# A change to a kernel

A Trainium2 kernel in raw Bass. Each change is traced through the code before it is run; then its result is given, and at the end why.

## The inputs

From the reference program:

~~~python
kernel_name = 'mk_conv_seq_d4_conv_nchw512_24daa1'
~~~

The reference program's inputs, by name, type and shape:

~~~text
x: float32 [2, 512, 32, 32]
L0_conv_bn1_g: float32 [512]
L0_conv_bn1_b: float32 [512]
L0_conv_bn2_g: float32 [512]
L0_conv_bn2_b: float32 [512]
L0_conv_qw: float32 [8, 64, 64]
L0_conv_kw: float32 [8, 64, 64]
L0_conv_vw: float32 [8, 64, 64]
L0_conv_out_w: float32 [512, 512]
L0_conv_out_b: float32 [512]
L0_conv_off_dw_w: float32 [64, 1, 6, 6]
L0_conv_off_dw_b: float32 [64]
L0_conv_off_pw_w: float32 [2, 64]
L0_conv_cpb_w1: float32 [2, 128]
L0_conv_cpb_b1: float32 [128]
L0_conv_cpb_w2: float32 [128, 128]
L0_conv_cpb_b2: float32 [128]
L0_conv_cpb_w3: float32 [128, 1]
L0_conv_cpb_b3: float32 [1]
L0_conv_mlp_w1: float32 [2048, 512]
L0_conv_mlp_b1: float32 [2048]
L0_conv_mlp_w2: float32 [512, 2048]
L0_conv_mlp_b2: float32 [512]
L1_conv_dw_w: float32 [256, 1, 3, 3]
L1_conv_dw_b: float32 [256]
L1_conv_pw_w: float32 [512, 256, 1, 1]
L1_conv_pw_b: float32 [512]
L1_conv_off_w: float32 [18, 512, 3, 3]
L1_conv_off_b: float32 [18]
L1_conv_dc_w: float32 [512, 512, 3, 3]
L1_conv_dc_b: float32 [512]
L1_conv_ln_g: float32 [512]
L1_conv_ln_b: float32 [512]
L1_conv_a_dw_w: float32 [256, 1, 3, 3]
L1_conv_a_dw_b: float32 [256]
L1_conv_a_pw_w: float32 [512, 256, 1, 1]
L1_conv_a_pw_b: float32 [512]
L2_conv_wq: float32 [64, 512]
L2_conv_bq: float32 [64]
L2_conv_wk: float32 [64, 512]
L2_conv_bk: float32 [64]
L2_conv_wv: float32 [512, 512]
L2_conv_bv: float32 [512]
L2_conv_gamma: float32 [1]
L3_conv_gn_scale: float32 [512]
L3_conv_gn_bias: float32 [512]
L3_conv_W_qkv: float32 [512, 1536]
L3_conv_b_qkv: float32 [1536]
L3_conv_W_out: float32 [512, 512]
L3_conv_b_out: float32 [512]
~~~

## The kernel

This version passes the check below. Parts that the changes do not touch are left out, as marked.

~~~python
from contextlib import ExitStack
import itertools
import math
import numpy as np
import concourse.bass as bass
from concourse import mybir
F32 = mybir.dt.float32
F32R = mybir.dt.float32r
BF16 = mybir.dt.bfloat16
I32 = mybir.dt.int32
U32 = mybir.dt.uint32
ALU = mybir.AluOpType
ACT = mybir.ActivationFunctionType
AX = mybir.AxisListType
P = 128
B, C, H, W = 2, 512, 32, 32
HW = H * W
TOK = B * HW
CT = C // P
NF = 512
NT = TOK // NF
GROUPS, DH = 8, 64
PAIRS = CT * B
NJ = 64
KPI = 16
HID = 4 * C
class Scope:
    used, held = [], ExitStack()
    def __init__(self, nc, stack, tag):
        self.nc, self.stack, self.tag = nc, stack, tag
    def sb(self, name, shape, dt=F32, side=None):
        return self.stack.enter_context(self.nc.sbuf_tensor(f"{self.tag}_{name}", shape, dt, side=side))
    def ps(self, name, shape):
        return self.stack.enter_context(self.nc.psum_tensor(f"{self.tag}_{name}", shape, F32))
    def sem(self, name):
        sem = Scope.held.enter_context(self.nc.semaphore(f"{self.tag}_{name}"))
        Scope.used.append(sem)
        return sem
# ... lines 39 to 44 left out
def layer0_sampling(nc, d, g):
    with ExitStack() as stack:
        s = Scope(nc, stack, "smp")
        Q, KBD, VBD, POS, PX, W1P = g["Q"], g["KBD"], g["VBD"], g["POS"], g["POSX"], g["W1P"]
        vec, ident = g["vec"], g["ident"]
        V = g["V"]
# ... lines 51 to 54 left out
        PR = H + 4
        QP = s.sb("qpad", [P, PAIRS * PR + 4, 4, W // 4 + 1])
        s1 = s.sb("s1", [P, CT])
        OFF = s.sb("off", [P, PAIRS * 9, 8])
# ... lines 59 to 64 left out
        KV = OFF[:].rearrange("p a x -> p (a x)")[:, 0:PAIRS * NJ].rearrange("p (a j) -> p a j", j=NJ)
# ... lines 66 to 71 left out
        pq = s.ps("pq", [P, 4, NF])
        pt = s.ps("pt", [P, 2, 4, P])
        pk = s.ps("pk", [P, PAIRS, NJ])
        po = s.ps("po", [P, NF])
        x_in = [s.sem(f"x_in{t}") for t in range(CT)]
        small_in, qw_in, w_in = s.sem("small_in"), s.sem("qw_in"), s.sem("w_in")
# ... lines 78 to 80 left out
        q_mm, q_ready, qp_ready = s.sem("q_mm"), s.sem("q_ready"), s.sem("qp_ready")
# ... lines 82 to 85 left out
        xt_mm, xt_ready = s.sem("xt_mm"), s.sem("xt_ready")
        kv_mm, kv_ready, k_mm, kbd_ready, v_mm, vbd_ready = (s.sem("kv_mm"), s.sem("kv_ready"), s.sem("k_mm"),
# ... lines 88 to 103 left out
        def _(sp):
# ... lines 105 to 111 left out
            for gh in range(2):
                rows = slice(gh * DH, gh * DH + DH)
# ... lines 114 to 118 left out
            for gh in range(2):
                rows = slice(gh * DH, gh * DH + DH)
# ... lines 121 to 134 left out
        def _(pool):
# ... lines 136 to 140 left out
            last = H + 1 + (PAIRS - 1) * PR
            rows = QP[:].rearrange("p h f i -> p h (f i)")
# ... lines 143 to 207 left out
        def _(act):
# ... lines 209 to 216 left out
            act.activation(OFG.rearrange("p (a j) -> p a j", j=NJ),
                           OFF[:].rearrange("p (a y) x -> p a (y x)", y=9)[:, :, 0:NJ], ACT.Gelu,
                           bias=V("off_dw_b")).then_inc(gelu_done, 1)
# ... lines 220 to 246 left out
        def _(v):
# ... lines 248 to 254 left out
            def queries(t):
                for n in range(NT):
                    b, half = divmod(n, 2)
                    row = (t * B + b) * PR + 1 + half * (NF // W)
                    v.wait_ge(q_ready, t * NT + n + 1)
                    columns = Q[:, t, n * NF:(n + 1) * NF].rearrange("p (h i f) -> p h f i", f=4, i=W // 4)
                    v.tensor_copy(QP[:, row:row + NF // W, 1:4, 0:W // 4], columns[:, :, 0:3, :]).then_inc(qp_ready, 1)
                    v.tensor_copy(QP[:, row:row + NF // W, 0, 1:W // 4 + 1], columns[:, :, 3, :]).then_inc(qp_ready, 1)
# ... lines 263 to 388 left out
def layer0_bias(nc, d, g):
    with ExitStack() as stack:
        s = Scope(nc, stack, "cpb")
        POS, POSX, W1P, V = g["POS"], g["POSX"], g["W1P"], g["V"]
# ... lines 393 to 398 left out
        RING = 8
# ... lines 400 to 408 left out
        w_in, split, win_zero, win_ready = s.sem("w_in"), s.sem("split"), s.sem("win_zero"), s.sem("win_ready")
# ... lines 410 to 437 left out
        def spread(eng, group, half):
            rows = NF // W
# ... lines 440 to 502 left out
        def _(pe):
            def layer1(quad):
                half, j, _ = quad_of(quad)
                for r in range(4):
                    rows = slice(32 * r, 32 * r + 32)
# ... lines 508 to 632 left out
def layer0_attention(nc, d, g):
    with ExitStack() as stack:
        s = Scope(nc, stack, "att")
        Q, KBD, VBD, AO, ident = g["Q"], g["KBD"], g["VBD"], g["AO"], g["ident"]
        NC = HW // P
# ... lines 638 to 640 left out
        AT = s.sb("at", [P, 2, HW])
        MX, SU = s.sb("mx", [P, 2, NC * 2]), s.sb("su", [P, 2, NC * 2])
        ps = s.ps("ps", [P, 2, NC, P])
        pa = s.ps("pa", [P, NC, P])
# ... lines 645 to 648 left out
        at_mm, at_ready, pv_mm, out_ready = s.sem("at_mm"), s.sem("at_ready"), s.sem("pv_mm"), s.sem("out_ready")
# ... lines 650 to 725 left out
        def _(act):
# ... lines 727 to 729 left out
            def outputs(a):
                for n in range(2):
                    act.wait_ge(pv_mm, 2 * a + n + 1)
                    act.copy(af[:, a * HW + n * NF:a * HW + (n + 1) * NF], pv[:, n, :]).then_inc(out_ready, 1)
# ... lines 734 to 746 left out
def layer0_mlp(nc, d, g):
    with ExitStack() as stack:
        s = Scope(nc, stack, "mlp")
        X, AO, WO, W1, W2, V = g["X"], g["AO"], g["WO"], g["W1"], g["W2"], g["V"]
        HT = HID // P
        RING = 6
# ... lines 753 to 759 left out
        ZERO = s.sb("zero", [P, C // 2])
        blank, borders = s.sem("blank"), s.sem("borders")
        py = s.ps("py", [P, CT, NF])
# ... lines 763 to 781 left out
        def _(sp):
            sp.wait_ge(blank, 1)
            HP = H + 4
# ... lines 785 to 796 left out
        def _(pe):
# ... lines 798 to 816 left out
            def first(n, m):
# ... lines 818 to 945 left out
def layer1(nc, d, g):
    with ExitStack() as stack:
        s = Scope(nc, stack, "dc")
        X, GATE, V, ident, WX = g["X"], g["GATE"], g["V"], g["ident"], g["X_AS_WEIGHTS"]
        HP = H + 4
        TAPS, K2 = 9, 2
        CHUNKS = HW // P
        S = NT * TAPS * 4
        SLOTS, GR, YR = 3, 5, 4
# ... lines 955 to 959 left out
        DH = s.sb("dh", [P, CT, TOK], F32R)
# ... lines 961 to 970 left out
        ONE, LJ = s.sb("one", [P, P], F32R), s.sb("lj", [P, C])
# ... lines 972 to 974 left out
        RS = s.sb("rs", [P, CT, B])
        OF = s.sb("of", [P, NF])
        OT = s.sb("ot", [P, NT, 18, 4])
        A = {n: s.sb(n, [P, S]) for n in ("py", "px", "fy", "fx", "gy", "gx")}
# ... lines 979 to 984 left out
        LM, LR, LN = (s.sb("lm", [P, NT, 4, 2]), s.sb("lr", [P, NT, 4]), s.sb("ln", [P, NT, 4]))
        py = s.ps("py4", [P, CT, NF])
        pn = s.ps("pn", [P, CT, NF])
# ... lines 988 to 994 left out
        in_a, w_in, grid_in, dcb_in = s.sem("in_a"), s.sem("w_in"), s.sem("grid_in"), s.sem("dcb_in")
# ... lines 996 to 1003 left out
        at, pooled, pool_dw, gate_mm, ga_ready, gsum, gate = (s.sem("at"), s.sem("pooled"), s.sem("pool_dw"),
# ... lines 1005 to 1011 left out
        part, sampled = s.sem("part"), s.sem("sampled")
        l_mean, l_var, l_std, l_rstd, l_shift, normed = (s.sem("l_mean"), s.sem("l_var"), s.sem("l_std"), s.sem("l_rstd"),
                                                         s.sem("l_shift"), s.sem("normed"))
        n_mm, sig, d_whole, gated, x_back, x_ready = (s.sem("n_mm"), s.sem("sig"), s.sem("d_whole"), s.sem("gated"),
                                                      [s.sem(f"x_back{n}") for n in range(NT)], s.sem("x_ready"))
# ... lines 1017 to 1022 left out
        def _(sp):
# ... lines 1024 to 1038 left out
            for i, (tap, b) in enumerate(ORDER):
                if tap >= SLOTS:
                    sp.wait_ge(sampled, (PLACE[tap - SLOTS, b] + 1) * CHUNKS)
                pixels = table[tap % SLOTS][b].rearrange("(y x) c -> y x c", x=HP)
# ... lines 1043 to 1092 left out
        def _(pe):
# ... lines 1094 to 1096 left out
            for half in range(2):
                for tap in range(TAPS):
                    ky, kx = divmod(tap, 3)
# ... lines 1100 to 1117 left out
            for k in range(CT):
                for tap in range(TAPS):
                    ky, kx = divmod(tap, 3)
# ... lines 1121 to 1138 left out
            for i, (tap, b) in enumerate(ORDER):
                pe.wait_ge(wh_ready, tap + 1)
                pe.wait_ge(wl_ready, tap + 1)
                for c in range(CHUNKS):
                    j = i * CHUNKS + c
                    pixels = slice(b * HW + c * P, b * HW + (c + 1) * P)
# ... lines 1145 to 1170 left out
        def _(act):
# ... lines 1172 to 1227 left out
            def deviations(n):
                act.activation(LR[:, n, :], LM[:, n, :, 1], ACT.Sqrt, scale=1.0 / C, bias=V("eps5")).then_inc(l_std, 1)
                act.wait_ge(l_shift, n + 1)
                for q in range(4):
                    act.activation(ACC[:, n * 4 + q, :], ACC[:, n * 4 + q, :], ACT.Identity, scale=LR[:, n, q:q + 1],
                                   bias=LN[:, n, q:q + 1]).then_inc(normed, 1)
# ... lines 1234 to 1263 left out
        def _(v):
            v.wait_ge(edged, 2)
            for i, (b, t) in enumerate(HALVES[:-1]):
                v.wait_ge(xp_ready, i + 1)
                o = DW[:, t, b * HW:(b + 1) * HW].rearrange("p (h w) -> p h w", h=H)
                for tap in range(TAPS):
                    ky, kx = divmod(tap, 3)
# ... lines 1271 to 1323 left out
            for a, name in enumerate("yx"):
                v.tensor_copy(A["f" + name][:], IY[:, a, :]).then_inc(at, 1)
            n += 2
            v.wait_ge(at, n)
            for name in "yx":
                v.tensor_tensor(A["g" + name][:], A["f" + name][:], A["p" + name][:], ALU.is_gt).then_inc(at, 1)
            n += 2
            v.wait_ge(at, n)
            for name in "yx":
                v.tensor_tensor(A["f" + name][:], A["f" + name][:], A["g" + name][:], ALU.subtract).then_inc(at, 1)
            n += 2
            v.wait_ge(at, n)
            for name in "yx":
                v.tensor_tensor(A["p" + name][:], A["p" + name][:], A["f" + name][:], ALU.subtract).then_inc(at, 1)
            v.scalar_tensor_tensor(A["fy"][:], A["fy"][:], float(HP), A["fx"][:], ALU.mult, ALU.add).then_inc(at, 1)
            n += 3
            v.wait_ge(at, n)
            v.tensor_tensor(A["fy"][:], A["fy"][:], GRID[:, 2, :], ALU.add).then_inc(at, 1)
            for name in "yx":
                v.tensor_scalar(A["g" + name][:], A["p" + name][:], -1.0, 1.0, ALU.mult, ALU.add).then_inc(at, 1)
            n += 3
            v.wait_ge(at, n)
            v.tensor_copy(IDX[:, 0, :], A["fy"][:]).then_inc(at, 1)
            v.tensor_scalar(IDX[:, 1, :], A["fy"][:], float(HP), None, ALU.add).then_inc(at, 1)
            n += 2
            v.wait_ge(at, n)
            v.sem_inc(idx_ready, 1)
            for k, (ny, nx) in enumerate((("gy", "gx"), ("gy", "px"), ("py", "gx"), ("py", "px"))):
                v.tensor_tensor(WT[:, k, :], A[ny][:], A[nx][:], ALU.mult).then_inc(at, 1)
            n += 4
            v.wait_ge(at, n)
# ... lines 1355 to 1361 left out
            def sample(u, tap, b, c):
# ... lines 1363 to 1366 left out
                for k in range(4):
                    if k:
                        v.wait_ge(part, u * 3 + k)
                    v.scalar_tensor_tensor(o, G[:, u % GR, k // 2, (k % 2) * C:(k % 2 + 1) * C], WT[:, k, col:col + 1],
                                           DCB[:] if tap == 0 and k == 0 else o, ALU.mult, ALU.add
                                           ).then_inc(part if k < 3 else sampled, 1)
            def shifts(n):
                v.wait_ge(l_std, n + 1)
                v.reciprocal(LR[:, n, :], LR[:, n, :]).then_inc(l_rstd, 1)
# ... lines 1376 to 1381 left out
            def output(n, m):
                cols = slice(n * NF, (n + 1) * NF)
                if m == 0:
                    v.wait_ge(x_back[n], 16)
                    v.wait_ge(gate, 1)
                v.wait_ge(gated, n * CT + m + 1)
                v.scalar_tensor_tensor(X[:, m, cols], OUT[:, m, :], GATE[:, m, n // 2:n // 2 + 1], X[:, m, cols],
                                       ALU.add, ALU.mult).then_inc(x_ready, 1)
            for i, (tap, b) in enumerate(ORDER):
                for c in range(CHUNKS):
# ... lines 1392 to 1398 left out
                    if i == len(ORDER) - 2:
                        (gated_part if c % 2 == 0 else output)(0, c // 2)
                    elif i == len(ORDER) - 1:
                        if c < CT:
                            gated_part(1, c)
                        if 0 < c <= CT:
                            output(1, c - 1)
            for m in range(CT):
                gated_part(2, m)
            for m in range(CT):
                output(2, m)
            shifts(3)
            for m in range(CT):
                gated_part(3, m)
            for m in range(CT):
                output(3, m)
def layer2(nc, d, g):
    with ExitStack() as stack:
        s = Scope(nc, stack, "lin")
# ... lines 1418 to 1485 stand in the diff
                    if i >= 2:
                        pe.wait_ge(xt_a if i % 2 == 0 else xt_v, i // 2)
                    for k in range(CT):
# ... lines 1489 to 1632 stand in the diff
        X, V = g["X"], g["V"]
        qk_parts, v_heads = g["qk_parts"], g["v_heads"]
        NC, HEADS, RING = HW // P, C // DH, 4
        BV, AVG = g["B_V"], g["GROUP_AVG"]
        HH, HL = s.sb("hh", [P, CT, TOK], F32R), s.sb("hl", [P, CT, TOK], F32R)
        WQH, WQL, WVH, WVL = g["W_PARTS"]
        FULL = s.sb("full", [P, CT, NF])
        ST = s.sb("st", [P, CT, NT, 6])
        MV, GM = s.sb("mv", [P, CT, B, 2]), s.sb("gm", [P, CT, B, 2])
        DV, RS, SH = s.sb("dv", [P, CT, B]), s.sb("rs", [P, CT, B]), s.sb("sh", [P, CT, B])
        R1, R2 = s.sb("r1", [P, RING, NF], F32R), s.sb("r2", [P, RING, NF], F32R)
        VE = s.sb("ve", [P, RING, C])
        pg = s.ps("pg", [P, 2, NF])
        pq = s.ps("pq", [P, RING, NF])
        pv = s.ps("pv", [P, 2, C])
        stats, mv_ready, avg_mm, step = (s.sem(n) for n in ("stats", "mv_ready", "avg_mm", "step"))
        std, full, hh_ready, hl_ready, qk_mm, r1_ready, r2_ready = (s.sem(n) for n in ("std", "full", "hh_ready", "hl_ready", "qk_mm", "r1_ready", "r2_ready"))
        v_mm, v_ready, x_out = s.sem("v_mm"), s.sem("v_ready"), s.sem("x_out")
# ... lines 1651 to 1656 left out
        def _(sp):
            sp.dma_start(g["x_dram"], X[:].rearrange("p t n -> p (t n)")).then_inc(x_out, 16)
# ... lines 1659 to 1678 left out
        def _(pe):
# ... lines 1680 to 1699 left out
            with pe.Fori(0, NT) as n:
                col = bass.ds(n * NF, NF)
                for m in range(2 * CT):
# ... lines 1703 to 1707 left out
                    mm.then_inc(qk_mm, 1)
        @block.scalar
        def _(act):
            act.wait_ge(step, 4)
            act.activation(RS[:], DV[:], ACT.Sqrt, bias=V("eps6")).then_inc(std, 1)
            act.wait_ge(step, 8)
            for i in range(NT * CT):
# ... lines 1715 to 1717 left out
                act.activation(FULL[:, m, :], X[:, m, n * NF:(n + 1) * NF], ACT.Identity,
                               bias=SH[:, m, n // 2:n // 2 + 1], scale=RS[:, m, n // 2:n // 2 + 1]).then_inc(full, 1)
            with act.Fori(0, NT) as n:
                for m in range(2 * CT):
                    act.wait_ge(qk_mm, n * 2 * CT + m + 1)
                    act.wait_ge(part_out[m % RING], n * 32 * PER + 32 * (m // RING) + 16)
                    act.activation(R1[:, m % RING, :], pq[:, m % RING, :], ACT.Identity, bias=V("b_qk", m)).then_inc(r1_ready, 1)
# ... lines 1725 to 1774 left out
def layer3_attention(nc, d, g):
    with ExitStack() as stack:
        s = Scope(nc, stack, "sa")
        AO, ident = g["AO"], g["ident"]
        qk_parts, v_heads = g["qk_parts"], g["v_heads"]
        af = AO[:].rearrange("p t n -> p (t n)")
        NC = HW // P
        STEPS = 2 * NC
        UNITS = 2 * NC
        SLOTS = 3
# ... lines 1785 to 1794 left out
        MM = s.sb("mm", [P, 2, UNITS], F32R)
        MT = s.sb("mt", [2 * UNITS, 2, P], F32R)
        RC = s.sb("rc", [P, NF])
        ONE, ZERO = s.sb("one", [P, DH]), s.sb("zero", [2, HW])
        MXP = s.sb("mxp", [P, UNITS, 2])
        pa, pb = s.ps("pa", [P, 2, NF]), s.ps("pb", [P, 2, NF])
# ... lines 1801 to 1815 left out
        PIECES = 4
# ... lines 1817 to 1894 left out
        def _(pe):
            def first_pass(pair, n):
                u, c = divmod(n, NC)
                j, cols, out = pair % SLOTS, slice(c * P, (c + 1) * P), bank(pair, n)
                for half in range(2):
                    if maxima_taken(pair, n, half):
                        pe.wait_ge(max_done, maxima_taken(pair, n, half))
                    keys = slice(half * NF, (half + 1) * NF)
# ... lines 1903 to 1910 left out
            def second_pass(pair, u, c):
                half, k = divmod(c, NC)
                j, keys, cols = pair % SLOTS, slice(k * P, (k + 1) * P), slice(half * NF, (half + 1) * NF)
# ... lines 1914 to 1990 left out
        def _(v):
            def unit_max(pair, n):
# ... lines 1993 to 1996 left out
                else:
                    for half in range(2):
                        v.wait_ge(a_mm, (pair * UNITS + n) * 2 + half + 1)
                        v.tensor_reduce(MXP[:, n, half:half + 1], pa[:, half, :], AX.X, ALU.max).then_inc(max_done, 1)
            def maxima(pair):
# ... lines 2002 to 2010 left out
                v.tensor_tensor(MM[:, 1, :], MX[:], MM[:, 0, :].bitcast(F32), ALU.subtract).then_inc(m_step, 1)
            def invert(pair, half, piece):
# ... lines 2013 to 2018 left out
                v.reciprocal(RC[:, cols], psm[:, cols]).then_inc(rec_done, 1)
            def scale(pair, half):
                h = pair * 2 + half
                at = pair * HW + half * NF
                v.wait_ge(rec_done, (h + 1) * PIECES)
                v.wait_ge(pv_mm, h + 1)
                v.tensor_tensor(af[:, at:at + NF], po[:, half, :], RC[:], ALU.mult).then_inc(out_ready, 1)
# ... lines 2026 to 2045 left out
def layer3_project(nc, d, g, out):
    with ExitStack() as stack:
        s = Scope(nc, stack, "op")
        X, AO, V = g["X"], g["AO"], g["V"]
        WO = g["W_OUT"]
        py = s.ps("py", [P, 2 * CT, NF])
        y_mm, x_ready, stored = s.sem("y_mm"), s.sem("x_ready"), s.sem("stored")
# ... lines 2053 to 2056 left out
        def _(sp):
            sp.dma_start(X[:].rearrange("p t n -> p (t n)"), g["x_dram"]).then_inc(x_in, 16)
            for n in range(NT):
                b, half = divmod(n, 2)
                for m in range(CT):
                    sp.wait_ge(x_ready, n * CT + m + 1)
                    sp.dma_start(out.rearrange("b (t p) h w -> t p b (h w)", p=P)[m, :, b, half * NF:(half + 1) * NF],
                                 X[:, m, n * NF:(n + 1) * NF]).then_inc(stored, 16)
            sp.wait_ge(stored, 16 * NT * CT)
        @block.tensor
        def _(pe):
            for n in range(NT):
                for m in range(CT):
                    i = n * CT + m
                    if i >= BANKS:
                        pe.wait_ge(x_ready, i - BANKS + 1)
# ... lines 2073 to 2075 left out
                    mm.then_inc(y_mm, 1)
        @block.vector
        def _(v):
            v.wait_ge(x_in, 16)
            for n in range(NT):
                for m in range(CT):
                    i = n * CT + m
                    o = X[:, m, n * NF:(n + 1) * NF]
                    v.wait_ge(y_mm, i + 1)
                    v.scalar_tensor_tensor(o, py[:, i % BANKS, :], V("b_out", m), o, ALU.add, ALU.add).then_inc(x_ready, 1)
class Columns:
    def __init__(self):
        self.at, self.n, self.tile = {}, 0, None
    def add(self, name, width):
        self.at[name] = self.n
        self.n += width
    def __call__(self, name, col=0, n=1):
        return self.tile[:, self.at[name] + col:self.at[name] + col + n]
# ... lines 2094 to 2100 stand in the diff
                 ("eps5", 1), ("eps6", 1)]
def columns():
    c = Columns()
    for name, width in WEIGHT_COLUMNS + SHAPE_COLUMNS:
        c.add(name, width)
    return c
def shape_columns():
    f = np.float32
    p = np.arange(P)
    group, half, axis, term = p // 32, (p // 16) % 2, (p // 8) % 2, p % 8
    key = 8 * half + 4 * (term == 6) + group
    u_of = np.array([0, 1, 2, 0, 1, 0, 9, 9])
    w_of = np.array([0, 0, 0, 1, 1, 2, 0, 1])
    up, wp = u_of[term], w_of[term]
    one = ((term >= 6) & ~((axis == 1) & (term == 7))).astype(f)
    wp = np.where((axis == 1) & (term == 6), 2, wp)
    cols = [(-(p % W)).astype(f)[:, None],
            np.stack([-(4 * c + p // W) for c in range(8)], 1).astype(f),
            np.stack([wp == k for k in range(3)], 1).astype(f),
# ... lines 2120 to 2126 left out
            np.full((P, 1), 1e-5, f), np.full((P, 1), 1e-6, f)]
    return np.concatenate(cols, axis=1).astype(f)
def sample_grid():
    n, tap, q = (a.reshape(1, -1) for a in np.meshgrid(np.arange(NT), np.arange(9), np.arange(4), indexing="ij"))
    p = np.arange(P)[:, None]
    return np.stack([(n % 2) * (NF // W) + q * (P // W) + p // W + tap // 3 - 1, p % W + tap % 3 - 1 + 0 * n,
                     2 * (W + 4) + 2 + 0 * n + 0 * p], axis=1).astype(np.float32)
def lay_out(inputs):
    i = {k.replace("_conv", ""): np.asarray(v) for k, v in inputs.items()}
    col = lambda a: a.reshape(-1, P).T
    both = lambda a: np.concatenate([a, a], axis=0)
    taps = lambda a: a.reshape(-1, P, 9).transpose(1, 0, 2).reshape(P, -1)
    qkv = lambda a: a.reshape(-1, C // DH, 3, DH).transpose(0, 2, 1, 3).reshape(-1, 3 * C).squeeze()
    every = lambda a: np.broadcast_to(a.reshape(1, -1), (P, a.size))
    w = {"bn1_g": col(i["L0_bn1_g"]), "bn1_b": col(i["L0_bn1_b"]), "bn2_g": col(i["L0_bn2_g"]), "bn2_b": col(i["L0_bn2_b"]),
         "out_b": col(i["L0_out_b"]), "mlp_b1": col(i["L0_mlp_b1"]), "mlp_b2": col(i["L0_mlp_b2"]),
         "off_dw_b": both(i["L0_off_dw_b"].reshape(64, 1)), "off_dw_w": both(i["L0_off_dw_w"].reshape(64, 36)),
         "off_pw_w": both(i["L0_off_pw_w"].T), "cpb_b2": i["L0_cpb_b2"].reshape(P, 1), "cpb_w3": i["L0_cpb_w3"].reshape(P, 1),
         "cpb_b3": every(i["L0_cpb_b3"]), "cpb_w1": i["L0_cpb_w1"].T, "cpb_b1": i["L0_cpb_b1"].reshape(P, 1),
# ... lines 2146 to 2152 stand in the diff
    w1 = i["L0_cpb_w1"]
    w1rows = np.concatenate([np.concatenate([w1[a][None]] * 6 + [i["L0_cpb_b1"][None]] * 2) for _ in range(8) for a in (0, 1)])
    return {"x": i["x"], "vec": vec, "ident": np.eye(P, dtype=np.float32), "sample_grid": sample_grid(),
            "qwT": i["L0_qw"].transpose(0, 2, 1), "kwT": i["L0_kw"].transpose(0, 2, 1), "vwT": i["L0_vw"].transpose(0, 2, 1),
            "w1rows": w1rows, "cpb_w2": i["L0_cpb_w2"],
            "pw_wT": i["L1_pw_w"][:, :, 0, 0].T, "a_pw_wT": i["L1_a_pw_w"][:, :, 0, 0].T,
# ... lines 2159 to 2166 stand in the diff
            "out_wT": i["L0_out_w"].T, "mlp_w1T": i["L0_mlp_w1"].T, "mlp_w2T": i["L0_mlp_w2"].T}
def build(nc, d, out):
    next_lot()
    with ExitStack() as stack:
        s = Scope(nc, stack, "net")
        g = {"V": columns()}
        g["vec"] = g["V"].tile = s.sb("vec", [P, g["V"].n])
        g["ident"] = s.sb("ident", [P, P])
        with ExitStack() as room:
            g["X_AS_WEIGHTS"] = Scope(nc, room, "net").sb("conv_w", [P, 2, 2, CT, C], F32R)
        g["X"] = s.sb("x", [P, CT, TOK])
        with ExitStack() as l0:
            a = Scope(nc, l0, "l0")
            SPARE = 16
            g["bias_dram"] = nc.dram_tensor("bias_dram", (SPARE + GROUPS * B * NJ, HW), F32).ap()
            g["bias"] = g["bias_dram"][SPARE:, :]
            g["Q"] = a.sb("q", [P, CT, TOK])
            attention = ExitStack()
# ... lines 2185 to 2216 left out
        with ExitStack() as l3:
# ... lines 2218 to 2228 left out
            weights_in = g["weights_in"] = a.sem("weights_in")
            def prefetch_layer3(sp):
                for tile, src in ((g["GROUP_AVG"], d["group_avg"]), (g["B_V"], d["b_v_rows"]),
                                  (g["W_V"], d["w_vT"].rearrange("(k p) o -> p k o", p=P)),
                                  (g["W_QK"], d["w_qkT"].rearrange("(k p) o -> p k o", p=P))):
                    sp.dma_start(tile[:], src).then_inc(weights_in, 16)
            g["prefetch"], g["prefetch_done"] = prefetch_layer3, lambda sp: sp.wait_ge(weights_in, 64)
# ... lines 2236 to 2261 left out
~~~

## The check

Each version is built for the chip and then run in the instruction-level simulator with its race detector on. The run must end, and the outputs must be finite and agree with the reference within bounds. A version can fail by a data race, a semaphore race, a deadlock, NaN or inf, wrong values, a read of memory that it has not written, or a refusal by the build. The simulator fills memory that was never written with NaN and refuses most reads of bytes that still belong to an earlier tile.

## Change 1, to the kernel above

~~~diff
--- before.py
+++ after.py
@@ -1418,68 +1418,57 @@
         X, V, ident = g["X"], g["V"], g["ident"]
         D, NC = DH, HW // P
         PARAM = 10.0
-        WQ, WK = s.sb("wq", [P, CT, D]), s.sb("wk", [P, CT, D])
-        WV = s.sb("wv", [P, CT, C])
-        BK, BV = s.sb("bk", [P, D]), s.sb("bv", [D, C])
-        KT = s.sb("kt", [P, B, NC, D])
-        KM, KR = s.sb("km", [P, B, NC, D]), s.sb("kr", [P, B, NC, D])
-        QT = s.sb("qt", [D, NT, NF])
-        QM, QR = s.sb("qm", [D, NT, NF]), s.sb("qr", [D, NT, NF])
+        WQK = s.sb("wqk", [P, CT, 2, P])
+        WV, BV = s.sb("wv", [P, CT, C]), s.sb("bv", [P, C])
+        HI, LO, F = s.sb("hi", [P, NT, NF]), s.sb("lo", [P, NT, NF]), s.sb("f", [P, NT, NF])
         XT = s.sb("xt", [P, B, NC, C])
-        KX = s.sb("kx", [D, B, C])
-        KXT = s.sb("kxt", [P, B, CT, D])
-        KV = s.sb("kv", [D, B, C])
-        KS = s.sb("ks", [D, B])
-        KSB = s.sb("ksb", [D, B, D])
-        RN = s.sb("rn", [D, NT, NF])
-        QN = QM
+        KR = s.sb("kr", [P, NC, 2, D])
+        KX, KXT, KV = s.sb("kx", [P, C]), s.sb("kxt", [P, CT, P]), s.sb("kv", [P, B, C])
+        KS, KSB = s.sb("ks", [P, B]), s.sb("ksb", [P, B, D])
+        RN, QN = s.sb("rn", [P, NF]), s.sb("qn", [P, B, NF])
         ONE = s.sb("one", [P, 1])
-        pq, pk = s.ps("pq", [D, NF]), s.ps("pk", [P, NC, D])
-        px, pa = s.ps("px", [P, 2, C]), s.ps("pa", [P, 2, NF])
-        pkx, pks = s.ps("pkx", [D, C]), s.ps("pks", [D, NF])
+        pq, px = s.ps("pq", [P, 2, NF]), s.ps("px", [P, 2, C])
+        pk, pkx = s.ps("pk", [P, NC, D]), s.ps("pkx", [P, C])
+        pks, pn = s.ps("pks", [P, NF]), s.ps("pn", [P, NF])
+        pa = pq
         weights_in = g["weights_in"]
-        w_in, one, q_mm, q_raw, k_mm, k_raw = (s.sem("w_in"), s.sem("one"), s.sem("q_mm"), s.sem("q_raw"),
-                                               s.sem("k_mm"), s.sem("k_raw"))
-        q_low, q_high, q_exp, q_ready = s.sem("q_low"), s.sem("q_high"), s.sem("q_exp"), s.sem("q_ready")
-        k_low, k_high, k_exp, k_ready = s.sem("k_low"), s.sem("k_high"), s.sem("k_exp"), s.sem("k_ready")
+        wqk_in, w_in, one = s.sem("wqk_in"), s.sem("w_in"), s.sem("one")
+        qk_mm, lo_min, hi_ready, lo_exp, f_ready = (s.sem(n) for n in ("qk_mm", "lo_min", "hi_ready", "lo_exp", "f_ready"))
         xt_mm, xt_a, xt_v = s.sem("xt_mm"), s.sem("xt_a"), s.sem("xt_v")
-        kx_mm, kx_ready, ks_ready, kxt_mm, kxt_ready, kv_mm, kv_ready, ksb_ready = (
-            s.sem(n) for n in ("kx_mm", "kx_ready", "ks_ready", "kxt_mm", "kxt_ready", "kv_mm", "kv_ready", "ksb_ready"))
+        k_mm, kr_a, kr_v, kx_mm, kx_ready, ks_ready, ksb_ready, kxt_mm, kxt_ready, kv_mm, kv_ready = (
+            s.sem(n) for n in ("k_mm", "kr_a", "kr_v", "kx_mm", "kx_ready", "ks_ready", "ksb_ready", "kxt_mm", "kxt_ready",
+                               "kv_mm", "kv_ready"))
         n_mm, rn_ready, qn_ready, at_mm, x_ready = (s.sem(n) for n in ("n_mm", "rn_ready", "qn_ready", "at_mm", "x_ready"))
-        norms = [pq[:], pk[0:D].rearrange("p c d -> p (c d)")]
         split_h, split_l = s.sem("split_h"), s.sem("split_l")
         block = s.block()
         PIECES = ([(g["W_V"][:, k, :], g["W_PARTS"][2][:, k, :], g["W_PARTS"][3][:, k, :]) for k in range(CT)] +
                   [(g["W_QK"][:, k, c:c + NF], g["W_PARTS"][0][:, k, c:c + NF], g["W_PARTS"][1][:, k, c:c + NF])
                    for k in range(CT) for c in (0, NF)])
+        def of_queries(n):
+            return slice(0, D) if n % 2 == 0 else slice(D, P)
+        def of_keys(n):
+            return slice(D, P) if n % 2 == 0 else slice(0, D)
         @block.sync
         def _(sp):
-            sp.dma_start(WQ[:], d["wqT"].rearrange("(k p) o -> p k o", p=P)).then_inc(w_in, 16)
-            sp.dma_start(WK[:], d["wkT"].rearrange("(k p) o -> p k o", p=P)).then_inc(w_in, 16)
+            sp.dma_start(WQK[:], d["wqkT"].rearrange("(k p) a o -> p k a o", p=P)).then_inc(wqk_in, 16)
             sp.dma_start(WV[:], d["wvT"].rearrange("(k p) o -> p k o", p=P)).then_inc(w_in, 16)
-            sp.dma_start(BK[:], d["bk_rows"]).then_inc(w_in, 16)
             sp.dma_start(BV[:], d["bv_rows"]).then_inc(w_in, 16)
             g["prefetch"](sp)
             for sem in g["spent"]:
                 sp.sem_clear(sem)
-            sp.wait_ge(w_in, 80)
+            sp.wait_ge(wqk_in, 16)
+            sp.wait_ge(w_in, 32)
             g["prefetch_done"](sp)
         @block.tensor
         def _(pe):
-            def queries(n):
-                if n:
-                    pe.wait_ge(q_raw, n)
+            def queries_keys(n):
+                if n >= 2:
+                    pe.wait_ge(lo_min, n - 1)
+                    pe.wait_ge(hi_ready, n - 1)
                 for k in range(CT):
-                    mm = pe.matmul(pq[:], WQ[:, k, :], X[:, k, n * NF:(n + 1) * NF], start=(k == 0), stop=(k == CT - 1))
-                mm.then_inc(q_mm, 1)
-            def keys(b):
-                if b:
-                    pe.wait_ge(k_raw, b)
-                for c in range(NC):
-                    at = b * HW + c * P
-                    for k in range(CT):
-                        mm = pe.matmul(pk[:, c, :], X[:, k, at:at + P], WK[:, k, :], start=(k == 0), stop=(k == CT - 1))
-                mm.then_inc(k_mm, 1)
+                    mm = pe.matmul(pq[:, n % 2, :], WQK[:, k, n % 2, :], X[:, k, n * NF:(n + 1) * NF],
+                                   start=(k == 0), stop=(k == CT - 1))
+                mm.then_inc(qk_mm, 1)
             def pixels(b):
                 for c in range(NC):
                     i = b * NC + c
@@ -1489,144 +1478,201 @@
                         mm = pe.transpose(px[:, i % 2, k * P:(k + 1) * P], X[:, k, b * HW + c * P:b * HW + (c + 1) * P],
                                           ident[:])
                     mm.then_inc(xt_mm, 1)
+            def keys(b):
+                if b:
+                    pe.wait_ge(kr_a, b)
+                    pe.wait_ge(kr_v, b)
+                for n in range(2 * b, 2 * b + 2):
+                    pe.wait_ge(f_ready, n + 1)
+                    rows = of_keys(n)
+                    for c in range(NC // 2):
+                        mm = pe.transpose(pk[:, n % 2 * NC // 2 + c, :], F[rows, n, c * P:(c + 1) * P], ident[rows, rows])
+                mm.then_inc(k_mm, 1)
             def key_products(b):
-                pe.wait_ge(k_ready, b + 1)
+                pe.wait_ge(kr_a, b + 1)
+                pe.wait_ge(kr_v, b + 1)
                 pe.wait_ge(xt_a, (b + 1) * NC // 2)
                 pe.wait_ge(xt_v, (b + 1) * NC // 2)
                 if b:
                     pe.wait_ge(kv_ready, b)
                     pe.wait_ge(ks_ready, b)
                 for c in range(NC):
-                    pe.matmul(pkx[:], KR[:, b, c, :], XT[:, b, c, :], start=(c == 0), stop=(c == NC - 1))
+                    pe.matmul(pks[:, 0:1], KR[:, c].rearrange("p a d -> p (a d)"), ONE[:], start=(c == 0), stop=(c == NC - 1))
                 for c in range(NC):
-                    mm = pe.matmul(pks[:, 0:1], KR[:, b, c, :], ONE[:], start=(c == 0), stop=(c == NC - 1))
+                    mm = pe.matmul(pkx[:], KR[:, c].rearrange("p a d -> p (a d)"), XT[:, b, c, :],
+                                   start=(c == 0), stop=(c == NC - 1))
                 mm.then_inc(kx_mm, 1)
             def key_values(b):
                 pe.wait_ge(kx_ready, b + 1)
+                if b:
+                    pe.wait_ge(kxt_ready, b)
+                else:
+                    pe.wait_ge(xt_a, B * NC // 2)
                 for k in range(CT):
-                    mm = pe.transpose(px[:, 0, k * D:(k + 1) * D], KX[:, b, k * P:(k + 1) * P], ident[0:D, 0:D])
+                    mm = pe.transpose(px[:, 0, k * P:(k + 1) * P], KX[:, k * P:(k + 1) * P], ident[:])
                 mm.then_inc(kxt_mm, 1)
                 pe.wait_ge(kxt_ready, b + 1)
                 for k in range(CT):
-                    mm = pe.matmul(pkx[:], KXT[:, b, k, :], WV[:, k, :], start=(k == 0), stop=(k == CT - 1))
+                    mm = pe.matmul(pkx[:], KXT[:, k, :], WV[:, k, :], start=(k == 0), stop=(k == CT - 1))
                 mm.then_inc(kv_mm, 1)
-            def outputs(b):
+            def norms(b):
                 pe.wait_ge(ksb_ready, b + 1)
+                if b:
+                    pe.wait_ge(rn_ready, b)
                 for n in range(2 * b, 2 * b + 2):
-                    pe.wait_ge(q_ready, n + 1)
-                    if n >= 2:
-                        pe.wait_ge(rn_ready, n - 1)
-                    pe.matmul(norms[n % 2], KSB[:, b, :], QR[:, n, :], start=True, stop=True).then_inc(n_mm, 1)
+                    rows = of_queries(n)
+                    mm = pe.matmul(pn[rows, :], KSB[rows, b, :], F[rows, n, :], start=True, stop=True)
+                mm.then_inc(n_mm, 1)
+            def outputs(b, first, last):
                 pe.wait_ge(kv_ready, b + 1)
-                for n in range(2 * b, 2 * b + 2):
+                for i in range(b * 2 * CT + first, b * 2 * CT + last):
+                    n, m = divmod(i, CT)
+                    rows = of_queries(n)
                     pe.wait_ge(qn_ready, n + 1)
-                    for m in range(CT):
-                        i = n * CT + m
-                        if i >= 2:
-                            pe.wait_ge(x_ready, i - 1)
-                        pe.matmul(pa[:, i % 2, :], KV[:, b, m * P:(m + 1) * P], QN[:, n, :], start=True, stop=True
-                                  ).then_inc(at_mm, 1)
-            pe.wait_ge(w_in, 80)
+                    if i >= 2:
+                        pe.wait_ge(x_ready, i - 1)
+                    pe.matmul(pa[:, i % 2, :], KV[rows, b, m * P:(m + 1) * P], QN[rows, b, :], start=True, stop=True
+                              ).then_inc(at_mm, 1)
+            pe.wait_ge(wqk_in, 16)
+            queries_keys(0)
+            queries_keys(1)
+            pixels(0)
+            queries_keys(2)
+            keys(0)
+            queries_keys(3)
             pe.wait_ge(one, 1)
-            for b in range(B):
-                keys(b)
-                queries(2 * b)
-                pixels(b)
-                queries(2 * b + 1)
-                if b:
-                    pe.wait_ge(q_raw, 2 * b + 2)
-                    outputs(b - 1)
-                key_products(b)
-                key_values(b)
-            outputs(B - 1)
+            key_products(0)
+            pixels(1)
+            pe.wait_ge(w_in, 32)
+            key_values(0)
+            norms(0)
+            keys(1)
+            key_products(1)
+            outputs(0, 0, 2)
+            norms(1)
+            key_values(1)
+            outputs(0, 2, 2 * CT)
+            outputs(1, 0, 2 * CT)
         @block.gpsimd
         def _(pool):
             pool.memset(ONE[:], 1.0).then_inc(one, 1)
-            for n in range(NT):
-                pool.wait_ge(q_raw, n + 1)
-                pool.tensor_scalar(QR[:, n, :], QT[:, n, :], 0.0, PARAM, ALU.max, ALU.mult).then_inc(q_high, 1)
-                if n == 1:
-                    for i, (whole, high, low) in enumerate(PIECES):
-                        pool.wait_ge(split_h, i + 1)
-                        pool.tensor_tensor(low, whole, high.bitcast(F32), ALU.subtract).then_inc(split_l, 1)
+            for i, (whole, high, low) in enumerate(PIECES):
+                pool.wait_ge(split_h, i + 1)
+                pool.tensor_tensor(low, whole, high.bitcast(F32), ALU.subtract).then_inc(split_l, 1)
         @block.scalar
         def _(act):
+            def high(n):
+                act.wait_ge(qk_mm, n + 1)
+                act.activation(HI[:, n, :], pq[:, n % 2, :], ACT.Relu, bias=V("bqk", n % 2)).then_inc(hi_ready, 1)
+            def exponential(n):
+                act.wait_ge(lo_min, n + 1)
+                act.activation(LO[:, n, :], LO[:, n, :], ACT.Exp, scale=PARAM).then_inc(lo_exp, 1)
+            def pixels(b, c):
+                act.wait_ge(xt_mm, b * NC + c + 1)
+                act.copy(XT[:, b, c, :], px[:, 0, :]).then_inc(xt_a, 1)
             def keys(b):
-                act.wait_ge(k_low, b + 1)
-                act.activation(KM[:, b], KM[:, b], ACT.Exp, scale=PARAM).then_inc(k_exp, 1)
-            def query_bias(n):
-                act.wait_ge(q_mm, n + 1)
-                act.activation(QT[:, n, :], pq[:], ACT.Identity, bias=V("bq")[0:D, :]).then_inc(q_raw, 1)
-            def query_exp(n):
-                act.wait_ge(q_low, n + 1)
-                act.activation(QM[:, n, :], QM[:, n, :], ACT.Exp, scale=PARAM).then_inc(q_exp, 1)
-            act.wait_ge(w_in, 80)
-            for b in range(B):
-                keys(b)
-                query_bias(2 * b)
-                for c in range(0, NC, 2):
-                    i = b * NC + c
-                    act.wait_ge(xt_mm, i + 1)
-                    act.copy(XT[:, b, c, :], px[:, 0, :]).then_inc(xt_a, 1)
-                query_bias(2 * b + 1)
+                act.wait_ge(k_mm, b + 1)
+                if b:
+                    act.wait_ge(kx_mm, b)
+                act.copy(KR[:, :, 0, :], pk[:]).then_inc(kr_a, 1)
+            def key_products(b):
                 act.wait_ge(kx_mm, b + 1)
-                act.copy(KX[:, b, :], pkx[:]).then_inc(kx_ready, 1)
+                if b:
+                    act.wait_ge(kxt_mm, b)
+                act.copy(KX[:], pkx[:]).then_inc(kx_ready, 1)
                 act.wait_ge(kxt_mm, b + 1)
-                act.copy(KXT[:, b], px[:, 0, 0:CT * D].rearrange("p (k o) -> p k o", k=CT)).then_inc(kxt_ready, 1)
-                query_exp(2 * b)
-                query_exp(2 * b + 1)
-                if b == 0:
-                    act.wait_ge(weights_in, 64)
-                    for whole, high, low in PIECES:
-                        act.copy(high, whole).then_inc(split_h, 1)
+                if b:
+                    act.wait_ge(kv_mm, b)
+                act.copy(KXT[:], px[:, 0, :].rearrange("p (k o) -> p k o", k=CT)).then_inc(kxt_ready, 1)
+            high(0)
+            exponential(0)
+            high(1)
+            pixels(0, 0)
+            exponential(1)
+            for c in range(2, NC, 2):
+                pixels(0, c)
+            high(2)
+            keys(0)
+            exponential(2)
+            high(3)
+            exponential(3)
+            act.wait_ge(weights_in, 64)
+            for i, (whole, part, _) in enumerate(PIECES):
+                act.copy(part, whole).then_inc(split_h, 1)
+            for c in range(0, NC, 2):
+                pixels(1, c)
+            key_products(0)
+            keys(1)
+            key_products(1)
         @block.vector
         def _(v):
-            def outputs(b):
-                for n in range(2 * b, 2 * b + 2):
-                    v.wait_ge(n_mm, n + 1)
-                    v.reciprocal(RN[:, n, :], norms[n % 2]).then_inc(rn_ready, 1)
-                    v.wait_ge(rn_ready, n + 1)
-                    v.wait_ge(q_ready, n + 1)
-                    v.tensor_tensor(QN[:, n, :], QR[:, n, :], RN[:, n, :], ALU.mult).then_inc(qn_ready, 1)
-                for n in range(2 * b, 2 * b + 2):
-                    for m in range(CT):
-                        o = X[:, m, n * NF:(n + 1) * NF]
-                        v.wait_ge(at_mm, n * CT + m + 1)
-                        v.scalar_tensor_tensor(o, pa[:, (n * CT + m) % 2, :], V("gamma"), o, ALU.mult, ALU.add
-                                               ).then_inc(x_ready, 1)
-            v.wait_ge(w_in, 80)
-            for b in range(B):
+            def low(n):
+                v.wait_ge(qk_mm, n + 1)
+                v.tensor_scalar(LO[:, n, :], pq[:, n % 2, :], V("bqk", n % 2), 0.0, ALU.add, ALU.min).then_inc(lo_min, 1)
+            def feature(n):
+                v.wait_ge(hi_ready, n + 1)
+                v.wait_ge(lo_exp, n + 1)
+                v.scalar_tensor_tensor(F[:, n, :], HI[:, n, :], PARAM, LO[:, n, :], ALU.mult, ALU.add).then_inc(f_ready, 1)
+            def pixels(b, c):
+                v.wait_ge(xt_mm, b * NC + c + 1)
+                v.tensor_copy(XT[:, b, c, :], px[:, 1, :]).then_inc(xt_v, 1)
+            def keys(b):
                 v.wait_ge(k_mm, b + 1)
-                v.tensor_tensor(KT[:, b], pk[:], BK[:].unsqueeze(1).broadcast_to([P, NC, D]), ALU.add).then_inc(k_raw, 1)
-                v.wait_ge(k_raw, b + 1)
-                v.tensor_scalar(KM[:, b], KT[:, b], 0.0, None, ALU.min).then_inc(k_low, 1)
-                v.tensor_scalar(KR[:, b], KT[:, b], 0.0, PARAM, ALU.max, ALU.mult).then_inc(k_high, 1)
-                for c in range(1, NC, 2):
-                    i = b * NC + c
-                    v.wait_ge(xt_mm, i + 1)
-                    if b and c == 1:
-                        v.wait_ge(kxt_ready, b)
-                    v.tensor_copy(XT[:, b, c, :], px[:, 1, :]).then_inc(xt_v, 1)
-                    if c == 3:
-                        v.wait_ge(k_high, b + 1)
-                        v.wait_ge(k_exp, b + 1)
-                        v.tensor_tensor(KR[:, b], KR[:, b], KM[:, b], ALU.add).then_inc(k_ready, 1)
-                for n in range(2 * b, 2 * b + 2):
-                    v.wait_ge(q_raw, n + 1)
-                    v.tensor_scalar(QM[:, n, :], QT[:, n, :], 0.0, None, ALU.min).then_inc(q_low, 1)
                 if b:
-                    outputs(b - 1)
+                    v.wait_ge(kx_mm, b)
+                v.tensor_copy(KR[:, :, 1, :], pk[:]).then_inc(kr_v, 1)
+            def key_sums(b):
                 v.wait_ge(kx_mm, b + 1)
                 v.tensor_copy(KS[:, b:b + 1], pks[:, 0:1]).then_inc(ks_ready, 1)
                 v.wait_ge(ks_ready, b + 1)
-                v.tensor_scalar(KSB[:, b, :], KS[:, b:b + 1].broadcast_to([D, D]), 1e-10, None, ALU.add).then_inc(ksb_ready, 1)
+                v.tensor_scalar(KSB[:, b, :], KS[:, b:b + 1].broadcast_to([P, D]), 1e-10, None, ALU.add).then_inc(ksb_ready, 1)
+            def key_values(b):
                 v.wait_ge(kv_mm, b + 1)
                 v.scalar_tensor_tensor(KV[:, b, :], BV[:], KS[:, b:b + 1], pkx[:], ALU.mult, ALU.add).then_inc(kv_ready, 1)
-                for n in range(2 * b, 2 * b + 2):
-                    v.wait_ge(q_high, n + 1)
-                    v.wait_ge(q_exp, n + 1)
-                    v.tensor_tensor(QR[:, n, :], QR[:, n, :], QM[:, n, :], ALU.add).then_inc(q_ready, 1)
-            outputs(B - 1)
+            def inverse(b):
+                v.wait_ge(n_mm, b + 1)
+                if b:
+                    v.wait_ge(qn_ready, 2 * b)
+                v.reciprocal(RN[:], pn[:]).then_inc(rn_ready, 1)
+            def scaled(n):
+                rows = of_queries(n)
+                v.wait_ge(rn_ready, n // 2 + 1)
+                v.tensor_tensor(QN[rows, n // 2, :], F[rows, n, :], RN[rows, :], ALU.mult).then_inc(qn_ready, 1)
+            def output(i):
+                n, m = divmod(i, CT)
+                o = X[:, m, n * NF:(n + 1) * NF]
+                v.wait_ge(at_mm, i + 1)
+                v.scalar_tensor_tensor(o, pa[:, i % 2, :], V("gamma"), o, ALU.mult, ALU.add).then_inc(x_ready, 1)
+            low(0)
+            low(1)
+            feature(0)
+            pixels(0, 1)
+            feature(1)
+            for c in range(3, NC, 2):
+                pixels(0, c)
+            low(2)
+            keys(0)
+            feature(2)
+            low(3)
+            feature(3)
+            key_sums(0)
+            for c in range(1, NC, 2):
+                pixels(1, c)
+            v.wait_ge(w_in, 32)
+            key_values(0)
+            inverse(0)
+            keys(1)
+            scaled(0)
+            scaled(1)
+            key_sums(1)
+            output(0)
+            output(1)
+            inverse(1)
+            scaled(2)
+            scaled(3)
+            key_values(1)
+            for i in range(2, NT * CT):
+                output(i)
 def layer3_front(nc, d, g):
     with ExitStack() as stack:
         s = Scope(nc, stack, "gn")
@@ -2094,7 +2140,7 @@
 WEIGHT_COLUMNS = [("bn1_g", 4), ("bn1_b", 4), ("bn2_g", 4), ("bn2_b", 4), ("out_b", 4), ("mlp_b1", 16), ("mlp_b2", 4),
                   ("off_dw_b", 1), ("off_dw_w", 36), ("off_pw_w", 2), ("cpb_b2", 1), ("cpb_w3", 1), ("cpb_b3", 1), ("cpb_w1", 2), ("cpb_b1", 1),
                   ("pw_b", 4), ("off_b", 1), ("dw_w", 18), ("dw_b", 2), ("a_dw_w", 18), ("a_dw_b", 2), ("a_pw_b", 4),
-                  ("dc_b", 4), ("ln_g", 4), ("ln_b", 4), ("bq", 1), ("gamma", 1),
+                  ("dc_b", 4), ("ln_g", 4), ("ln_b", 4), ("bqk", 2), ("gamma", 1),
                   ("gn_scale", 4), ("gn_bias", 4), ("b_qk", 8), ("b_out", 4)]
 SHAPE_COLUMNS = [("neg_px", 1), ("neg_py", 8), ("w_part", 3), ("u_part", 3), ("u_one", 1), ("j_mask", KPI), ("half_mask", 2), ("axis_mask", 2),
                  ("grid_q", 32), ("j_grid", 128),
@@ -2146,7 +2192,7 @@
          "off_b": np.concatenate([np.pad(i["L1_off_b"], (0, 14)).reshape(32, 1)] * 4),
          "gn_scale": col(i["L3_gn_scale"]), "gn_bias": col(i["L3_gn_bias"]), "b_out": col(i["L3_b_out"]),
          "b_qk": col(qkv(i["L3_b_qkv"])[:2 * C]),
-         "bq": both(i["L2_bq"].reshape(64, 1)), "gamma": every(i["L2_gamma"]),
+         "bqk": np.stack([np.concatenate([i["L2_bq"], i["L2_bk"]]), np.concatenate([i["L2_bk"], i["L2_bq"]])], axis=1), "gamma": every(i["L2_gamma"]),
          **{n: taps(i["L1_" + n]) for n in ("dw_w", "a_dw_w")},
          **{n: col(i["L1_" + n]) for n in ("pw_b", "dw_b", "a_dw_b", "a_pw_b", "dc_b", "ln_g", "ln_b")}}
     vec = np.concatenate([w[n] for n, _ in WEIGHT_COLUMNS] + [shape_columns()], axis=1)
@@ -2159,8 +2205,8 @@
             "off_wT": i["L1_off_w"].transpose(2, 3, 1, 0).reshape(9, C, 18),
             "dc_b_rows": every(i["L1_dc_b"]),
             "dc_wT": i["L1_dc_w"].transpose(2, 3, 1, 0).reshape(9, C, C),
-            "wqT": i["L2_wq"].T, "wkT": i["L2_wk"].T, "wvT": i["L2_wv"].T,
-            "bk_rows": every(i["L2_bk"]), "bv_rows": every(i["L2_bv"])[0:DH],
+            "wqkT": np.stack([np.concatenate([i["L2_wq"], i["L2_wk"]]).T, np.concatenate([i["L2_wk"], i["L2_wq"]]).T], axis=1),
+            "wvT": i["L2_wv"].T, "bv_rows": every(i["L2_bv"]),
             "w_qkT": qkv(i["L3_W_qkv"])[:, :2 * C], "w_vT": qkv(i["L3_W_qkv"])[:, 2 * C:], "w_out": i["L3_W_out"],
             "b_v_rows": every(qkv(i["L3_b_qkv"])[2 * C:]),
             "group_avg": np.kron(np.eye(8, dtype=np.float32), np.full((16, 16), 1 / 16, np.float32)),
~~~

### Trace

1. Hunks.
- Hunk 1, allocations: fused `WQK`, features `HI`, `LO`, `F`, single-batch `KR`, `KX`, `KXT`, `RN`. PSUM: `pq` [P,2,512], `px`, `pk`, `pkx`, `pks`, `pn`; `pa = pq`. New semaphores `wqk_in`, `qk_mm`, `lo_min`, `hi_ready`, `lo_exp`, `f_ready`, `kr_a`, `kr_v`. PE gets `queries_keys`.
- Hunk 2: PE `keys` (transposes into `pk`), `key_products`, `key_values`, `norms`, `outputs` in a fixed order; new ACT and DVE streams; GpSimd loses the query op.
- Hunks 3 to 5: `bq` becomes `bqk` (2 columns); `wqkT` [C,2,128]; `bv_rows` has 128 rows.

2. PSUM space. `pq` 2 banks, `px` 2, `pk` 8·64·4 B = 2048 B = 1, `pkx` 1, `pks` 1, `pn` 1: 8 banks of 8. It fits exactly. SBUF per partition: `HI`, `LO`, `F` take 24 KiB against 24 KiB for the removed `QT`, `QM`, `QR`; `RN` falls from 8 KiB to 2 KiB; `KT`, `KM` are gone. No growth.

3. First use of `pq`. PE `queries_keys(0)` writes `pq[:, 0, :]`, all 128 partitions of one bank, and increments `qk_mm` to 1. Two readers wait on that value:
- ACT `high(0)`: `act.wait_ge(qk_mm, n + 1)`, then `act.activation(HI[:, n, :], pq[:, n % 2, :], ACT.Relu, ...)`.
- DVE `low(0)`: `v.wait_ge(qk_mm, n + 1)`, then `v.tensor_scalar(LO[:, n, :], pq[:, n % 2, :], ...)`.

Both are the first instruction of their engine. Does anything order one against the other? `high` has no wait on `lo_min`, and `low` has none on `hi_ready`. Both are released by the same increment and read the same bank on all four quadrants. The Trainium skill, page "PSUM — Partial Sum Buffer", states that any two different engines on one bank and quadrant collide, a ScalarE read against a VectorE read included, and that colliding readers can get wrong data. In the passing code `pq` was read by ACT only and `pk` by DVE only, so this pairing is new. This is an unordered PSUM bank conflict on the first trip.

4. Later trips of the same pair. n=1: ACT runs `exponential(0)` (waits `lo_min` ≥ 1), then `high(1)` at `qk_mm` ≥ 2; DVE `low(1)` waits only `qk_mm` ≥ 2. Bank `pq[:, 1]` is again shared without order. n=2: `high(2)` follows `pixels(0, 6)`, `low(2)` follows `pixels(0, 7)`; no edge joins them. n=3: `high(3)` follows `exponential(2)` (`lo_min` ≥ 3, which covers `low(2)` only), and `low(3)` follows `feature(2)` (`hi_ready` ≥ 3, which covers `high(2)` only). All four trips carry the conflict.

5. `pk`. ACT `act.copy(KR[:, :, 0, :], pk[:])` and DVE `v.tensor_copy(KR[:, :, 1, :], pk[:])` both wait `k_mm` ≥ b+1, plus `kx_mm` ≥ b for b=1. Both read the whole bank and neither waits on `kr_a` or `kr_v`. It is a second read-against-read conflict, met later than step 3.

6. Row tiles on PE. `keys(0)` transposes `F[64:128, 0]` into `pk[:, 0:4]`, then `F[0:64, 1]` into `pk[:, 4:8]` (`n % 2 * NC // 2 + c` gives 0..3 and 4..7). The operands start at partition 64 and then 0, so these are two row tiles writing one bank on the same quadrants. Between them stands only `pe.wait_ge(f_ready, 2)`, which is no completion wait on the earlier transposes. The same skill page says different row tiles writing one bank and quadrant need software synchronisation: a third possible conflict. `norms` writes `pn[0:64]` and `pn[64:128]`, which are different quadrants and so independent.

7. Reuse of `pq`. `queries_keys(2)` waits `lo_min` ≥ 1 and `hi_ready` ≥ 1, both readers of slot 0; n=3 waits ≥ 2 for slot 1. As `pa`: `outputs(0, 0, 2)` follows `keys(1)`, which waited `f_ready` ≥ 4; `feature(3)` waited `hi_ready` ≥ 4 and `lo_exp` ≥ 4, hence `lo_min` ≥ 4. From i=2 on, `x_ready` ≥ i−1 frees the slot. These writes are ordered.

8. `X` in place. `output(0)` overwrites `X` after `at_mm` ≥ 1. PE reads of `X` end with `pixels(1)`, whose results ACT and DVE consumed before `key_products(1)` (`xt_a`, `xt_v` ≥ 8), which precedes the first output matmul. The reads are complete by then.

9. `px`. `pixels` keeps `pe.wait_ge(xt_a if i % 2 == 0 else xt_v, i // 2)`. `key_values(0)` waits `xt_a` ≥ 8 = `B * NC // 2`, the last ACT copy out of `px[:, 0]`; `key_values(1)` waits `kxt_ready` ≥ 1. ACT reads bank 0 and DVE bank 1 only.

10. `pkx`, `pks`, `pn`. `pkx`: ACT copies `KX` at `kx_mm`; PE rewrites after `kx_ready` and `kxt_ready`; DVE reads at `kv_mm`; `key_products(1)` waits `kv_ready` ≥ 1 and `ks_ready` ≥ 1. `kx_mm` sits on the last `pkx` matmul, and the skill's TensorE page states matmuls end in program order, so `pks` is complete. `norms(1)` waits `rn_ready` ≥ 1; `inverse(1)` waits `qn_ready` ≥ 2 before overwriting `RN`. Each handover has its wait.

11. Deadlock. `keys(0)` needs `f_ready` 2, given before DVE's later pixel copies. `pixels(0)` at i=3 needs `xt_v` 1, after `low(1)` and `feature(0)`, which need `qk_mm` 2 at most. `key_values(0)` needs ACT `key_products(0)`, behind the split copies (`weights_in` 64, DMA only) and `pixels(1, c)`, already issued by PE. PE `keys(1)` needs `kr_a`, `kr_v` 1, given early. DVE `keys(1)` needs `k_mm` 2, issued after `norms(0)`, which needs `ksb_ready` 1. `norms(1)` needs `key_sums(1)`, ahead of `output(0)`. DVE `key_values(1)` precedes `output(2)`; PE `key_values(1)` precedes `outputs(0, 2, 8)`. No cycle.

12. Values. `F = 10·relu(z) + exp(10·min(z, 0))` matches the old `QR` and `KR`. Even n holds queries in rows 0:64, odd n in rows 64:128, in both `wqkT` and `bqk`. The duplicated `KR` gives `KS` and `KV` on both halves; `scaled` inputs start on the same partition. `QN[rows, b]` is written before its read through `qn_ready` ≥ n+1. DMA counts: `wqk_in` 16, `w_in` 32, each waited in full.

13. Weighing. The arithmetic, counts and slot reuse hold. The conflict of steps 3 and 4 has no ordering on any schedule and is reached at the first `qk_mm` increment; the `pk` conflicts of steps 5 and 6 come after. The forecast is a failure by PSUM bank conflict between ACT `high(0)` and DVE `low(0)` on `pq[:, 0, :]`.

Verdict before the run: it fails with a data race (chance of passing: 17 in 100).

### Result

The version failed with a data race.

~~~text
PsumBankConflict: PSUM bank conflict (core 0): Activation READ(lin_pq) and the earlier DVE READ(lin_pq) both use PSUM bank 0, partitions 0-31, and nothing orders them: the earlier instruction is DVE instruction #3980 and engine Activation is only synchronized with DVE instructions through #3979.
Prior Instruction I-12950 : DVE TensorScalarPtr wait:S[lin_qk_mm]>=1 out=[dt.float32@lin_lo_set:[[2048, 128], [1, 512]]] in=[dt.float32@lin_pq_set:[[1024, 128], [1, 512]], dt.float32@net_vec_set+146:[[367, 128], [1, 1]], 0] op0=AluOpType.add reverse0=False op1=AluOpType.min reverse1=False apply_transpose=False is_tensor_scalar_addr=False is_scalar_tensor_tensor=False is_tensor_tensor_scan=False negate_second_output=False  update:S[lin_lo_min]++1
Current Instruction I-12888 : ACT Activation wait:S[lin_qk_mm]>=1 out=[dt.float32@lin_hi_set:[[2048, 128], [1, 512]]] in=[dt.float32@lin_pq_set:[[1024, 128], [1, 512]], dt.float32@net_vec_set+146:[[367, 128], [1, 1]], 1, 0] func=ActivationFunctionType.Relu  update:S[lin_hi_ready]++1
~~~

## Trying a fix

Step 3 found it: DVE `low(0)` (I-12950) and ACT `high(0)` (I-12888) read `lin_pq`, bank 0, both released by `lin_qk_mm` >= 1. `low` must wait for `hi_ready`. Steps 5 and 6 need the same care: `pk` readers in turn, a completion wait between row tiles.

~~~diff
--- before.py
+++ after.py
@@ -1485,8 +1485,10 @@
                 for n in range(2 * b, 2 * b + 2):
                     pe.wait_ge(f_ready, n + 1)
+                    if n % 2:
+                        pe.wait_ge(k_mm, n)
                     rows = of_keys(n)
                     for c in range(NC // 2):
                         mm = pe.transpose(pk[:, n % 2 * NC // 2 + c, :], F[rows, n, c * P:(c + 1) * P], ident[rows, rows])
-                mm.then_inc(k_mm, 1)
+                    mm.then_inc(k_mm, 1)
             def key_products(b):
                 pe.wait_ge(kr_a, b + 1)
@@ -1572,5 +1574,5 @@
                 act.copy(XT[:, b, c, :], px[:, 0, :]).then_inc(xt_a, 1)
             def keys(b):
-                act.wait_ge(k_mm, b + 1)
+                act.wait_ge(k_mm, 2 * b + 2)
                 if b:
                     act.wait_ge(kx_mm, b)
@@ -1609,4 +1611,5 @@
             def low(n):
                 v.wait_ge(qk_mm, n + 1)
+                v.wait_ge(hi_ready, n + 1)
                 v.tensor_scalar(LO[:, n, :], pq[:, n % 2, :], V("bqk", n % 2), 0.0, ALU.add, ALU.min).then_inc(lo_min, 1)
             def feature(n):
@@ -1618,5 +1621,6 @@
                 v.tensor_copy(XT[:, b, c, :], px[:, 1, :]).then_inc(xt_v, 1)
             def keys(b):
-                v.wait_ge(k_mm, b + 1)
+                v.wait_ge(k_mm, 2 * b + 2)
+                v.wait_ge(kr_a, b + 1)
                 if b:
                     v.wait_ge(kx_mm, b)
~~~

Each `low(n)` now follows `high(n)`, and `high(n)` needs at most `lo_min` >= n through the preceding exponential, so no cycle forms. DVE `keys` follows ACT `keys`, which never waits on `kr_v`. `k_mm` now rises once per n, to 4; both readers wait for 2 or 4, and PE waits for 1 or 3 between row tiles. No tensor or semaphore is added. The remaining risk is a fault in the long new streams that the early stop hid. Chance of passing: 85 in 100.

The patched version passed the check.

The run confirms that the patched version passes; it was not run on a chip. The `hi_ready` wait cures the reported conflict. The `pk` hunks passed with it, but no run tested them alone. The two readers of `pq` and those of `pk` no longer overlap. "`low` must wait for `hi_ready`" is too strong: `high` waiting for `lo_min` would also order the pair.

## Why change 1 failed

The rule that decides the case comes from the Trainium skill, page "PSUM — Partial Sum Buffer": two different engines on one bank and 32-partition quadrant collide, read against read included. In the kernel before the change, ACT alone read the query results in `pq`, and the DVE read of the norms placed there later was ordered behind it. A chip would be harmed: that page reports status 1004 and mostly wrong data for colliding readers when the two accesses overlap.

The trace in hindsight. Step 3 decided it, naming the pair and the bank.

Step 3, "`pq` was read by ACT only and `pk` by DVE only": false for `pq`; the earlier kernel had `norms = [pq[:], ...]`, which DVE read in `v.reciprocal`, ordered by `pe.wait_ge(q_raw, 2 * b + 2)` and `n_mm`. Step 2's "No growth" holds: the tiles on the removed lines took 68,360 B per partition, and those on the added lines take 57,864 B.

No run reported the `pk` conflicts of steps 5 and 6. The patched version orders both: DVE `keys` waits for `kr_a`, and PE waits for `k_mm` between the two row tiles.

To carry over. When a PSUM bank gains a second accessor on another engine in the same 32-partition quadrant, check that one access is ordered after the other's completion, for example by a wait on its completion semaphore or through a chain of such waits. If both only wait on the matmul's semaphore, they stay free to collide on the bank.
